# A change to a kernel

A Trainium2 kernel in raw Bass. Each change is traced through the code before it is run; then its result is given, and at the end why.

## The inputs

From the reference program:

~~~python
kernel_name = 'mk_decoder_postln_d1_seqx_r8_cc8c5e'
~~~

The reference program's inputs, by name, type and shape:

~~~text
x: float32 [32, 64, 256]
ctx_2048: float32 [32, 64, 256]
L0_attn_w_project: float32 [768, 256]
L0_attn_w_out: float32 [256, 256]
L0_xattn_Wq: float32 [64, 64]
L0_xattn_bq: float32 [64]
L0_xattn_Wk: float32 [64, 64]
L0_xattn_bk: float32 [64]
L0_xattn_Wv: float32 [64, 64]
L0_xattn_bv: float32 [64]
L0_xattn_Wo: float32 [64, 64]
L0_xattn_bo: float32 [64]
L0_ffn_w1: float32 [1024, 256]
L0_ffn_b1: float32 [1024]
L0_ffn_ln_g: float32 [1024]
L0_ffn_ln_b: float32 [1024]
L0_ffn_w2: float32 [256, 1024]
L0_ffn_b2: float32 [256]
~~~

## The kernel

This version passes the check below. Parts that the changes do not touch are left out, as marked.

~~~python
from contextlib import ExitStack
import numpy as np
import concourse.bass as bass
from concourse import mybir
ALU = mybir.AluOpType
ACT = mybir.ActivationFunctionType
AXL = mybir.AxisListType
F32 = mybir.dt.float32
BF16 = mybir.dt.bfloat16
F16 = mybir.dt.float16
P = 128
D = 256
NPAIR = 16
SEQ = 64
SH, SD = 16, 16
XH, XC = 8, 8
# ... lines 17 to 22 left out
HALF, HH = 64, XH // 2
# ... lines 24 to 30 left out
class Pair:
    def __init__(self, turn, off):
        self.turn, self.off = turn, off
        self.v = 2 * turn + off
        self.p = off % 2
        self.uses = turn + off // 2
        self.ring, self.rounds = off % 3, off // 3
        self.slot, self.laps = off % 4, off // 4
    def plus(self, n):
        return Pair(self.turn, self.off + n)
class Event:
    def __init__(self, sem, steps):
        self.sem, self.steps = sem, steps
    def at(self, pair, step):
        return self.steps * pair.v + step
def build_layer(nc, x, xT, ctx, wpT, woT, xW, xB, rows, w1T, w2T, attn_tables, rotary_tables, out):
    with ExitStack() as outer:
        es = outer
        def sb(name, shape, dt=F32):
            return es.enter_context(nc.sbuf_tensor(name, shape, dt))
        def bank(name, dt=F32):
            return es.enter_context(nc.psum_tensor(name, [P, 2048 // (4 if dt == F32 else 2)], dt))
        def sem(name):
            return es.enter_context(nc.semaphore(name))
        def event(name, steps=1):
            return Event(sem(name), steps)
        rot_tab = sb("rot_tab", [P, 2, D])
        cos, sin = rot_tab[:, 0, :], rot_tab[:, 1, :]
        att_tab = sb("att_tab", [P, P + SEQ + 4])
        ident, mask = att_tab[:, 0:P], att_tab[:, P:P + SEQ]
        kmask = att_tab[:, P + SEQ:P + SEQ + 4]
        identb = sb("identb", [P, P], BF16)
        maskb = sb("maskb", [P, 8, SEQ], BF16)
        wp = sb("wp", [P, 2, 3 * D])
        wout = sb("wout", [P, 2, D])
        xw_all = sb("xw_all", [P, len(XW), P])
# ... lines 67 to 73 stand in the diff
        bvr, b2r = row_tab[:, 0:SEQ], row_tab[:, SEQ:SEQ + D]
        gam, bet, b1r = (row_tab[:, SEQ + D + INNER * k:SEQ + D + INNER * (k + 1)] for k in range(3))
        XALL = sb("XALL", [P, NPAIR, D])
# ... lines 77 to 83 left out
        identh = sb("identh", [P, P], F16)
# ... lines 85 to 90 left out
        g_b = [bank(f"g_b{n}") for n in range(2)]
        ln1 = event("ln1", 7)
        u_sb, ut_ps, u_nrm = event("u_sb", 2), event("ut_ps", 2), event("u_nrm", 4)
        at_ps, at_sb, xo_ps = event("at_ps"), event("at_sb"), event("xo_ps")
        ln2 = event("ln2", 7)
# ... lines 96 to 99 left out
        XT = sb("XT", [P, 2, 2, P])
        C = sb("C", [P, 4, D])
        QK = sb("QK", [P, 4, P])
        KM = sb("KM", [P, 2, 4, P])
        VS = sb("VS", [P, D])
# ... lines 105 to 115 left out
        KA = sb("KA", [P, 6, HH, D], BF16)
        VA = sb("VA", [P, 2, 2, 2, XH, 32])
        MX = sb("MX", [P, 2, 2, HH, 2])
        MR = sb("MR", [64, P], BF16)
        PB = sb("PB", [P, 4, 2, D])
        mx_b = [bank(f"mx_b{n}") for n in range(2)]
# ... lines 122 to 136 stand in the diff
        s_exp, s_sum, s_norm = event("s_exp", 2), event("s_sum", 2), event("s_norm")
        pt_ps, pt_sb = event("pt_ps", 2), event("pt_sb", 2)
        ao_ps, ao_sb, op_ps = event("ao_ps"), event("ao_sb"), event("op_ps")
        ro_ps = {n: event(n + "_ps") for n in "qk"}
        ro_sb = {n: event(n + "_rot", 2) for n in "qk"}
        split = {n: event(n + "_split", 5) for n in "qk"}
        xv_ps, xv_sb = event("xv_ps"), event("xv_sb")
# ... lines 144 to 147 left out
        mx_ps, mx_red = event("mx_ps", 16), event("mx_red", 16)
        mt_ps, mt_sb = event("mt_ps", 2), event("mt_sb", 4)
        e_ps, e_sb, pv = event("e_ps", 16), event("e_sb", 16), event("pv", 8)
# ... lines 151 to 155 left out
        def wait(eng, ev, pair, step):
            eng.wait_ge(ev.sem, ev.at(pair, step))
        def carry_wait():
# ... lines 159 to 164 stand in the diff
            return i.plus(n // 16), n % 16
        def u_transpose(pe, i, b, ps):
            wait(pe, u_sb, i, b + 1)
            for u in range(2):
                for s4 in range(2):
                    q = 2 * u + s4
                    last = nc.tensor.transpose(ps[:, P * q:P * q + P], US[:, s4, P * u:P * u + P], ident)
            last.then_inc(ut_ps.sem, 1)
        def att_transpose(pe, i, ps):
            wait(pe, u_nrm, i, 4)
            for u in range(2):
                last = nc.tensor.transpose(ps[:, P * u:P * u + P], AN[:, u].rearrange("p b c -> p (b c)"), ident)
            last.then_inc(at_ps.sem, 1)
        def x_out_proj(pe, i, ps):
            wait(pe, at_sb, i, 1)
            nc.tensor.matmul(ps[:, 0:D], xw["o"], AT[:, :], start=True, stop=True).then_inc(xo_ps.sem, 1)
# ... lines 181 to 185 left out
        def square_sum(act, i):
# ... lines 187 to 189 left out
            nc.scalar.activation(sqs[:].unsqueeze(1), XALL[:, bass.ds(i.v, 1), :], ACT.Square,
                                 accum_out=sumsq[:, bass.ds(i.v, 1)]).then_inc(s_sq, 1)
        def u_norm(dve, i, b, g):
# ... lines 193 to 202 left out
            nc.vector.tensor_tensor(AN[:, :, b, :].rearrange("p u (h c) -> p u h c", c=XC), sums[:, :, :, 0:XC],
                                    RD[:].rearrange("p (u h) -> p u h", u=2).unsqueeze(3).broadcast_to([P, 2, XH, XC]),
                                    ALU.mult).then_inc(u_nrm.sem, 1)
# ... lines 206 to 223 left out
        def rstd(pool, ev, i, mv, rs):
            wait(pool, ev, i, 3)
            nc.gpsimd.tensor_tensor(rs[:, 0:1], mv[:, 1:2], epsc[:], ALU.add).then_inc(ev.sem, 1)
            wait(pool, ev, i, 4)
            nc.gpsimd.tensor_tensor(rs[:, 1:2], rs[:, 0:1], half[:], ALU.pow).then_inc(ev.sem, 1)
            wait(pool, ev, i, 5)
            nc.gpsimd.tensor_scalar(rs[:, 2:3], mv[:, 0:1], rs[:, 1:2], -1.0, ALU.mult, ALU.mult).then_inc(ev.sem, 1)
        def bodies(eng, body):
            for k in range(-LEAD, NPAIR):
                body(Pair(0, k))
        @block.sync
        def _(sp):
            def load_x(a):
                if has(a, 2):
                    wait(sp, ln1, a.plus(-2), 1)
                sp.dma_start(X[:, a.p, :], x[bass.ds(a.v, 1)].rearrange("o p d -> (o p) d")).then_inc(ld_x[a.p], 16)
            def load_xT(a):
                if has(a, 2):
                    wait(sp, qk_ps, a.plus(-2), 1)
                    wait(sp, vs_ps, a.plus(-2), 1)
                sp.dma_start(XT[:, a.p], xT[bass.ds(a.v, 1)].rearrange("o p k t -> (o p) k t")).then_inc(ld_xT[a.p], 16)
            def load_c(j):
                if has(j, 4):
                    wait(sp, xv_ps, j.plus(-4), 1)
                    wait(sp, ro_ps["k"], j.plus(-4), 1)
                sp.dma_start(C[:, j.slot, :], ctx[bass.ds(j.v, 1)].rearrange("o p d -> (o p) d")).then_inc(ld_c[j.slot], 16)
            def store_parts(n, j):
                if has(j, 2):
                    sp.wait_ge(expand[n][j.plus(-2).ring], NEXPAND * (j.plus(-2).rounds + 1))
                wait(sp, split[n], j, 5)
                dst = parts_hbm[n][j.p].rearrange("t r x -> r t x")
                for slots, parts in (((0, 2), (0, 2)), ((2, 4), (1, 3))) if n == "q" else (((0, 3), (0, 3)), ((3, 4), (1, 2))):
                    sp.dma_start(dst[:, slice(*slots)], part[n][:, slice(*parts)]).then_inc(stored[n][j.p], 16)
            def expand_rows(n, j):
# ... lines 258 to 264 stand in the diff
                    src = parts_hbm[n][j.p].rearrange("t (e c w) x -> e c t (w x)", e=2, c=XC)[e]
                    first = src[:, 0:1].broadcast_to([XC, 3, 2 * HH * D]) if n == "q" else src[:, 0:3]
                    for g, group in enumerate((first, src[:, 1:4])):
                        low = HALF * e + 3 * XC * g
                        sp.dma_start(dst[low:low + 3 * XC, 2 * j.ring:2 * j.ring + 2].rearrange("p b h x -> p (b h x)"),
                                     group).then_inc(expand[n][j.ring], 16)
            def cross_values(a):
                if has(a, 1):
                    wait(sp, ao_ps, a.plus(-1), 1)
                wait(sp, vs_sb, a, 1)
                for b in range(2):
                    src, dst = slice(SEQ * b, SEQ * b + SEQ), slice(SEQ - SEQ * b, 2 * SEQ - SEQ * b)
                    sp.dma_start(VM[dst, b].rearrange("p (j e f) -> p j e f", e=2, f=SD)[:, :, 1 - b],
                                 VS[src, :].rearrange("p (j e f) -> p j e f", e=2, f=SD)[:, :, 1 - b]).then_inc(crossed, 16)
            def max_rows(i, b):
                wait(sp, mt_sb, i, 2 * b + 2)
                for m in range(2):
# ... lines 282 to 290 stand in the diff
            sp.dma_start(rot_tab[:], rotary_tables).then_inc(ld_cross, 16)
            load_xT(p1)
            load_x(p0)
            sp.dma_start(wout[:], woT.rearrange("(k p) n -> p k n", p=P)).then_inc(ld_cross, 16)
            load_c(p1)
            load_x(p1)
            load_c(p2)
# ... lines 298 to 308 stand in the diff
                sp.dma_start(row_tab[:], rows.rearrange("(a n) -> a n", a=1).broadcast_to([P, SEQ + D + 3 * INNER])).then_inc(ld_ffn, 16)
                store_parts("k", p1)
                expand_rows("k", p1)
            def body(i):
# ... lines 313 to 329 left out
                if real(i.plus(5)):
                    load_xT(i.plus(5))
                if i.v == 0:
                    sp.dma_start(w1f[:].rearrange("p (k n) -> p k n", k=2), w1T.rearrange("(k p) n -> p k n", p=P)).then_inc(ld_ffn, 16)
                    sp.dma_start(w2f[:].rearrange("p (k n) -> p k n", k=8), w2T.rearrange("(k p) n -> p k n", p=P)).then_inc(ld_ffn, 16)
# ... lines 335 to 337 left out
            bodies(sp, body)
        @block.tensor
        def _(pe):
            last_read = {}
            def use(bank, ev, pair, step):
                if bank.name in last_read:
# ... lines 344 to 360 stand in the diff
            def scores(a):
                for r in range(2):
                    ps = use(g_b[r], sc_sub, a, 4 - r)
# ... lines 364 to 370 stand in the diff
                                                    QK[HALF * r:HALF * r + HALF, c, SEQ * b:SEQ * b + SEQ],
                                                    KM[HALF * r:HALF * r + HALF, c, :, SEQ * b:SEQ * b + SEQ],
                                                    start=False, stop=True, skip_group_check=True)
                last.then_inc(sc_ps.sem, 1)
            def transpose_p(a):
                wait(pe, s_norm, a, 1)
                for g in range(2):
                    ps = use(g_b[2 - g], pt_sb, a, g + 1)
                    for j in range(4):
                        h = 2 * (4 * g + j)
                        last = nc.tensor.transpose(ps[:, P * j:P * j + P],
                                                   SP[:, h:h + 2, :].rearrange("p h s -> p (h s)"), ident)
                    last.then_inc(pt_ps.sem, 1)
            def self_pv(a):
                ps = use(g_b[2], ao_sb, a, 1)
                wait(pe, pt_sb, a, 2)
                wait(pe, vs_sb, a, 3)
                pe.wait_ge(crossed, 32 * (a.v + 1))
                for j in range(8):
                    for b in range(2):
                        col = P * (j // 4) + SEQ * b
                        last = nc.tensor.matmul(ps[32 * (j % 4):32 * (j % 4) + 32, col:col + SEQ],
# ... lines 393 to 395 left out
            def out_proj(a):
                ps = use(g_b[1], ln1, a, 1)
# ... lines 398 to 401 left out
            def rotary_proj(n, bank, j):
                pe.wait_ge(ld_cross, NCROSS)
                if n == "q":
                    wait(pe, ln1, j, 7)
                    src = XALL[:, j.v, :]
                else:
                    pe.wait_ge(ld_c[j.slot], 16 * (j.laps + 1))
                    src = C[:, j.slot, :]
                ps = use(bank, ro_sb[n], j, 2)
                nc.tensor.matmul(ps[:, 0:D], xw[n + "A"], src, start=True, stop=True)
                nc.tensor.matmul(ps[:, D:2 * D], xw[n + "B"], src, start=True, stop=True).then_inc(ro_ps[n].sem, 1)
            def xv_proj(v):
                pe.wait_ge(ld_c[v.slot], 16 * (v.laps + 1))
                ps = use(g_b[1], xv_sb, v, 1)
# ... lines 416 to 419 left out
            def max_ready(i, n):
                if n == 0:
                    pe.wait_ge(expand["q"][i.ring], NEXPAND * (i.rounds + 1))
                    pe.wait_ge(expand["k"][i.ring], NEXPAND * (i.rounds + 1))
# ... lines 424 to 437 left out
            def max_transpose(i, b, g):
                ps = use(g_b[g], mt_sb, i, 2 * b + 2)
# ... lines 440 to 442 left out
            def exp_ready(i, n):
                b = n // 8
                if n % 8 == 0:
                    pe.wait_ge(mrow[i.ring][b], NMROW * (i.rounds + 1))
                if has(i, 1) or n >= 2:
                    pe.wait_ge(e_sb.sem, 16 * i.v + n - 1)
            def exp_head(i, n, k):
                b, s4, sc, low = n // 8, (n // 4) % 2, (n // 2) % 2, HALF * (n % 2)
                h = 2 * s4 + k
                m = nc.tensor.matmul(e_b[n % 2][:, D * k:D * k + D],
                                     KA[low:low + K_EXP, 2 * i.ring + b, h, P * sc:P * sc + P],
                                     QA[low:low + K_EXP, 2 * i.ring + b, h, :], start=True, stop=True)
# ... lines 455 to 467 left out
                                            VA[:, i.p, sc, b, 4 * s4 + j, :], PB[:, (2 * m + j % 2) % 4, j // 2, :],
                                            start=sc == 0, stop=sc == 1)
                last.then_inc(pv.sem, 1)
# ... lines 471 to 481 stand in the diff
                    ahead, n = tile_at(i, s + AHEAD)
                    if real(ahead):
                        max_ready(ahead, n)
# ... lines 485 to 488 left out
                    if real(ahead):
                        max_head(ahead, n, 1)
                    if real(i):
# ... lines 492 to 519 stand in the diff
                        u_transpose(pe, i, 0, use(g_b[1], u_nrm, i, 2))
                    if s == 13 and real(a):
                        self_pv(a)
                    if s == 13 and i.v == 13:
                        weight_total(2)
                    if s == 15 and real(a):
                        out_proj(a)
                    if s and s % 2 == 0 and real(i):
# ... lines 528 to 570 stand in the diff
                part_r = SP[:].rearrange("p (c r k) s -> p c r (k s)", c=2, r=2)[:, :, r]
                nc.scalar.activation(part_r, part_r, ACT.Exp, scale=SD ** -0.5).then_inc(s_exp.sem, 1)
            def pt_copy(a):
                for g in range(2):
# ... lines 575 to 577 left out
                    nc.scalar.activation(PT[:, 4 * g:4 * g + 4, :].rearrange("p j t -> p (j t)"),
                                         g_b[2 - g][:, :], ACT.Copy).then_inc(pt_sb.sem, 1)
            def ao_copy(a):
# ... lines 581 to 583 left out
                nc.scalar.activation(AO[:].rearrange("p c t -> p (c t)"), g_b[2][:, 0:D], ACT.Copy).then_inc(ao_sb.sem, 1)
            def mt_copy(i, b, g):
                wait(act, mt_ps, i, b + 1)
                before = i.plus(b - 1)
                if b == 1 or has(i, 1):
                    act.wait_ge(mrow[before.ring][1 - b], NMROW * (before.rounds + 1))
                nc.scalar.activation(MR[0:16, :], g_b[g][0:16, 0:P], ACT.Copy, scale=-1.0).then_inc(mt_sb.sem, 1)
            def exp_tile(i, n):
# ... lines 592 to 594 left out
                nc.scalar.activation(PB[:, n % 4].rearrange("p e t -> p (e t)"), e_b[n % 2][:, :], ACT.Exp,
                                     scale=XC ** -0.5).then_inc(e_sb.sem, 1)
            def u_copy(i, b):
# ... lines 598 to 602 left out
                nc.scalar.activation(US[:].rearrange("p s t -> p (s t)"), u_b[:, :], ACT.Copy).then_inc(u_sb.sem, 1)
            def norm1(a):
                wait(act, ln1, a, 6)
                nc.scalar.activation(XALL[:, a.v, :], Y1[:], ACT.Identity, bias=rs1[:, 2:3], scale=rs1[:, 1:2]).then_inc(ln1.sem, 1)
            def xv_copy(v):
# ... lines 608 to 610 left out
                act.wait_ge(s_ones, 1)
                nc.scalar.activation(VA[:, v.p].rearrange("p s b h c -> p (s b) h c")[:, :, :, 0:XC],
                                     g_b[1][:, 0:D].rearrange("p (q h c) -> p q h c", q=4, h=XH),
                                     ACT.Copy).then_inc(xv_sb.sem, 1)
            def weight_sum(k):
                act.wait_ge(ld_ffn, 48)
                nc.scalar.activation((w1q, w2q)[k][:].rearrange("p k n -> p (k n)"), (w1f, w2f)[k][:], ACT.Abs,
# ... lines 618 to 643 stand in the diff
                    if real(i):
                        exp_tile(i, s)
                    if s == 0 and real(prev):
# ... lines 647 to 661 stand in the diff
                        u_copy(i, 0)
                    if s == 9 and real(nxt):
                        mt_copy(nxt, 0, 0)
                    if s == 12 and real(a):
                        pt_copy(a)
                    if s == 13 and real(prev):
                        norm2(act, prev)
# ... lines 669 to 675 stand in the diff
                        weight_sum((s - 7) // 2)
                    if i.v == 14 and s in (1, 3):
                        weight_round((s - 1) // 2)
# ... lines 679 to 691 stand in the diff
                              ALU.mult).then_inc(s_norm.sem, 1)
        def split_parts(eng, ops, n, j):
            ev = split[n]
            wait(eng, ro_sb[n], j, 2)
            a, b = rot[n][:, 0, :], rot[n][:, 1, :]
            ops.tensor_tensor(full[n][:], a, b, ALU.add).then_inc(ev.sem, 1)
            if has(j, 1):
                eng.wait_ge(stored[n][1 - j.p], NSTORE * (j.plus(-1).uses + 1))
            s0, s1, s2 = PART_SLOT[n]
            ops.tensor_tensor(part[n][:, s0, :], a, b, ALU.add).then_inc(ev.sem, 1)
            wait(eng, ev, j, 2)
            ops.tensor_tensor(part[n][:, s1, :], full[n][:], part[n][:, s0, :], ALU.subtract).then_inc(ev.sem, 1)
            wait(eng, ev, j, 3)
            ops.tensor_tensor(full[n][:], full[n][:], part[n][:, s0, :], ALU.subtract).then_inc(ev.sem, 1)
            wait(eng, ev, j, 4)
            ops.tensor_tensor(part[n][:, s2, :], full[n][:], part[n][:, s1, :], ALU.subtract).then_inc(ev.sem, 1)
        @block.vector
        def _(dve):
            def row_max(a, r):
                if r == 1:
                    wait(dve, sc_ps, a, 1)
                nc.vector.tensor_reduce(smax[:].rearrange("p (c r k) -> p c r k", c=2, r=2)[:, :, r],
                                        g_b[r][:, :].rearrange("p (c k s) -> p c k s", c=2, s=SEQ),
                                        AXL.X, ALU.max).then_inc(sc_sub.sem, 1)
            def minus_max(a, r):
                wait(dve, sc_sub, a, 2 - r)
                if r == 1 and has(a, 1):
                    wait(dve, pt_ps, a.plus(-1), 2)
                nc.vector.tensor_tensor(SP[:].rearrange("p (c r k) s -> p c r k s", c=2, r=2)[:, :, r],
                                        g_b[r][:, :].rearrange("p (c k s) -> p c k s", c=2, s=SEQ),
                                        smax[:].rearrange("p (c r k) -> p c r k", c=2, r=2)[:, :, r].unsqueeze(3)
                                        .broadcast_to([P, 2, 4, SEQ]), ALU.subtract).then_inc(sc_sub.sem, 1)
# ... lines 724 to 740 left out
            def rotate(n, bank, j):
                wait(dve, ro_ps[n], j, 1)
                if has(j, 1):
                    wait(dve, split[n], j.plus(-1), 2)
                for m, tab in ((0, cos), (1, sin)):
                    nc.vector.scalar_tensor_tensor(out=rot[n][:, m, :], in0=bank[:, D * m:D * m + D],
                                                   scalar=xb[n + "AB"[m]], in1=tab[:],
                                                   op0=ALU.add, op1=ALU.mult).then_inc(ro_sb[n].sem, 1)
            def max_tile(i, n):
# ... lines 750 to 753 left out
                nc.vector.tensor_reduce(MX[:, b, e, 2 * q:2 * q + 2, u],
                                        mx_b[n % 2][:, :].rearrange("p (e s) -> p e s", e=2),
                                        AXL.X, ALU.max).then_inc(mx_red.sem, 1)
            def mt_low(i, b, g):
                wait(dve, mt_sb, i, 2 * b + 1)
                nc.vector.scalar_tensor_tensor(out=MR[32:48, :], in0=g_b[g][0:16, 0:P], scalar=-1.0, in1=MR[0:16, :],
                                               op0=ALU.mult, op1=ALU.subtract).then_inc(mt_sb.sem, 1)
# ... lines 761 to 767 left out
                    nc.vector.tensor_scalar(q[:].rearrange("p k n -> p (k n)"), w[:], -1.0, None, ALU.max).then_inc(s_wclip[k], 1)
            def weight_scale():
                dve.wait_ge(s_wtot, 1)
# ... lines 771 to 780 stand in the diff
            def body(i):
                prev, nxt, j, a = i.plus(-1), i.plus(1), i.plus(2), i.plus(3)
                for s in range(16):
                    ahead, n = tile_at(i, s + AHEAD)
                    if real(ahead):
# ... lines 786 to 806 stand in the diff
                    if s == 13 and real(i):
                        u_norm(dve, i, 0, 1)
# ... lines 809 to 814 left out
                    if s in (5, 9) and i.v == 14:
                        weight_clip(0, s // 4 - 1)
# ... lines 817 to 842 stand in the diff
        def _(pool):
            for t, v in ((epsc, EPS), (half, -0.5)):
                nc.gpsimd.memset(t[:], v).then_inc(s_init, 1)
            nc.gpsimd.memset(VM[:], 0.0).then_inc(s_init, 1)
# ... lines 847 to 870 stand in the diff
                    self_norm(pool, nc.gpsimd, a)
                if real(prev):
                    rstd(pool, ln2, prev, mv2, rs2)
                if real(a):
                    split_parts(pool, nc.gpsimd, "k", a)
# ... lines 876 to 892 left out
        qb, qt_ps, qt_sb = event("qb"), event("qt_ps"), event("qt_sb")
        f_ps, f_sb, silu, xb2 = event("f_ps"), event("f_sb"), event("silu"), event("xb2")
        gelu, hn, rh, shift = event("gelu"), event("hn", 4), event("rh"), event("shift")
        zs, zg, yn, ymax, sqr = event("zs"), event("zg"), event("yn"), event("ymax"), event("sqr")
        ms, rq, fac = event("ms"), event("rq"), event("fac", 4)
        qd, q2_ps, q2_sb, z_ps = event("qd"), event("q2_ps"), event("q2_sb"), event("z_ps")
        zn, rz, zshift, on = event("zn", 4), event("rz"), event("zshift"), event("on")
# ... lines 900 to 962 left out
        def _(pool):
            def power(out, base):
                return nc.gpsimd.tensor_tensor(out, base, halves[:, 0:1], ALU.pow)
            def turn(t):
# ... lines 967 to 980 left out
                if i := pair_at(t, 3):
                    wait(pool, zs, i, 1)
                    nc.gpsimd.tensor_tensor(H[:, i.v, :], H[:, i.v, :], gam, ALU.mult).then_inc(zg.sem, 1)
                if z:
# ... lines 985 to 987 left out
                    nc.gpsimd.tensor_scalar(O[:, z.p, :], Z[:, z.ring, :], rsz[:, z.p, 1:2], rsz[:, z.p, 2:3],
                                            ALU.mult, ALU.add).then_inc(on.sem, 1)
# ... lines 990 to 994 left out
            for n in range(NPAIR):
                wait(pool, qb, Pair(0, n), 1)
# ... lines 997 to 1000 left out
        def _(pe):
# ... lines 1002 to 1031 left out
            pe.wait_ge(s_tab, 3)
# ... lines 1033 to 1041 left out
        def _(dve):
# ... lines 1043 to 1045 left out
            def factors(cols, n):
                c = cols
                nc.vector.tensor_scalar(sumsq[:, c], sumsq[:, c], 1.0 / D, EPS, ALU.mult, ALU.add).then_inc(s_pow, 1)
# ... lines 1049 to 1057 left out
            def quantise(i):
                if has(i, 2):
                    wait(dve, qt_ps, i.plus(-2), 1)
                nc.vector.tensor_scalar(QB[:, i.p, :], XALL[:, i.v, :], mul1[:, i.v:i.v + 1], ROUND16,
                                        ALU.mult, ALU.add).then_inc(qb.sem, 1)
            def first_bias(i):
# ... lines 1064 to 1066 left out
                nc.vector.scalar_tensor_tensor(out=YB[:, i.p, :], in0=f_b[i.p][:], scalar=deq1[:, i.v:i.v + 1],
                                               in1=b1r, op0=ALU.mult, op1=ALU.add).then_inc(f_sb.sem, 1)
            def turn(t):
                f, i, j, z = pair_at(t, 5), pair_at(t, 1), pair_at(t, 4), pair_at(t, 7)
                if f:
                    wait(dve, sqr, f, 1)
                    nc.vector.scalar_tensor_tensor(out=sc[:, f.v, 2:3], in0=sc[:, f.v, 0:1], scalar=1.0 / INNER, in1=epsc[:],
                                                   op0=ALU.mult, op1=ALU.add).then_inc(ms.sem, 1)
# ... lines 1075 to 1080 left out
                if s := pair_at(t, 2):
                    wait(dve, rh, s, 1)
                    nc.vector.scalar_tensor_tensor(out=rsh[:, s.p, 2:3], in0=mvh[:, s.p, 0:1], scalar=-1.0, in1=rsh[:, s.p, 1:2],
                                                   op0=ALU.mult, op1=ALU.mult).then_inc(shift.sem, 1)
# ... lines 1085 to 1087 left out
                if o := pair_at(t, 8):
                    wait(dve, rz, o, 1)
                    nc.vector.scalar_tensor_tensor(out=rsz[:, o.p, 2:3], in0=mvz[:, o.p, 0:1], scalar=-1.0, in1=rsz[:, o.p, 1:2],
                                                   op0=ALU.mult, op1=ALU.mult).then_inc(zshift.sem, 1)
                if f:
                    wait(dve, rq, f, 1)
                    nc.vector.tensor_scalar(sc[:, f.v, 4:5], sc[:, f.v, 1:2], sc[:, f.v, 3:4], 1e-5,
                                            ALU.mult, ALU.max).then_inc(fac.sem, 1)
                if i:
                    wait(dve, hn, i, 3)
                    nc.vector.tensor_tensor(rsh[:, i.p, 0:1], mvh[:, i.p, 1:2], epsc[:], ALU.add).then_inc(hn.sem, 1)
# ... lines 1099 to 1104 left out
                if z:
# ... lines 1106 to 1109 left out
                    nc.vector.scalar_tensor_tensor(out=Z[:, z.ring, :], in0=z_b[z.p][:, 0:D], scalar=sc[:, z.v, 7:8],
                                                   in1=XALL[:, z.v, :], op0=ALU.mult, op1=ALU.add).then_inc(zn.sem, 1)
                if f:
                    wait(dve, fac, f, 2)
                    nc.vector.scalar_tensor_tensor(out=sc[:, f.v, 6:7], in0=sc[:, f.v, 5:6], scalar=127.0, in1=sc[:, f.v, 3:4],
                                                   op0=ALU.mult, op1=ALU.mult).then_inc(fac.sem, 1)
                    nc.vector.scalar_tensor_tensor(out=sc[:, f.v, 7:8], in0=sc[:, f.v, 4:5], scalar=1.0 / 127.0, in1=wmean[:, 1:2],
                                                   op0=ALU.mult, op1=ALU.mult).then_inc(fac.sem, 1)
                if z:
                    wait(dve, zn, z, 1)
                    nc.vector.bn_stats(stz[:, z.p, :], Z[:, z.ring, :]).then_inc(zn.sem, 1)
# ... lines 1121 to 1124 left out
                if z:
# ... lines 1126 to 1130 left out
                    nc.vector.tensor_tensor(rsz[:, z.p, 0:1], mvz[:, z.p, 1:2], epsc[:], ALU.add).then_inc(zn.sem, 1)
# ... lines 1132 to 1147 left out
        def _(sp):
            for n in range(NPAIR):
                j = Pair(0, n)
                wait(sp, on, j, 1)
                sp.dma_start(out[j.v], O[:, j.p, :]).then_inc(st_o[j.p], 16)
            for p in range(2):
                sp.wait_ge(st_o[p], 16 * (NPAIR // 2))
def kernel(x, ctx_2048, L0_attn_w_project, L0_attn_w_out, L0_xattn_Wq, L0_xattn_bq, L0_xattn_Wk, L0_xattn_bk,
# ... lines 1156 to 1174 left out
    kmask = (np.arange(P)[:, None] % HALF) // SD == np.arange(4)[None, :]
# ... lines 1176 to 1207 left out
~~~

## The check

Each version is built for the chip and then run in the instruction-level simulator with its race detector on. The run must end, and the outputs must be finite and agree with the reference within bounds. A version can fail by a data race, a semaphore race, a deadlock, NaN or inf, wrong values, a read of memory that it has not written, or a refusal by the build. The simulator fills memory that was never written with NaN and refuses most reads of bytes that still belong to an earlier tile. The race detector takes semaphore waits and drains, with what follows from them, as order. Queue order serves between TensorE's matmuls and transposes, except in the row-tile case below; on another engine it does not order a compute instruction's write after an earlier compute instruction's read, whatever the distance. It also counts as data races, when nothing orders them, two engines on one PSUM bank and 32-partition quadrant, reads included; two matmuls from different row tiles of one tiling mode into one bank and quadrant; and two Pool instructions in which different Q7 cores both read or both write the same 16 partitions, the cores being counted from each operand's start partition. A wait on an engine's compute instruction covers its earlier compute instructions. Most reads of SBUF or PSUM bytes last written under another tensor's name are refused, padding included.

## Change 1, to the kernel above

~~~diff
--- before.py
+++ after.py
@@ -67,7 +67,7 @@
         xw = {n: xw_all[:, k, :] for k, n in enumerate(XW)}
         xb_all = sb("xb_all", [P, len(XBIAS)])
         xb = {n: xb_all[:, k:k + 1] for k, n in enumerate(XBIAS)}
-        half, epsc, unused = sb("half", [P, 1]), sb("epsc", [P, 1]), sb("unused", [P, 1])
+        half, epsc, unused, warm = sb("half", [P, 1]), sb("epsc", [P, 1]), sb("unused", [P, 1]), sb("warm", [P, 1])
         w1f, w2f = sb("w1f", [P, 2 * INNER]), sb("w2f", [P, 8 * D])
         w1q, w2q = sb("w1q", [P, 2, INNER], BF16), sb("w2q", [P, 8, D], BF16)
         row_tab = sb("row_tab", [P, SEQ + D + 3 * INNER])
@@ -122,15 +122,15 @@
         e_b = [bank(f"e_b{n}") for n in range(2)]
         u_b = bank("u_b")
         g_b.append(bank("g_b2"))
-        ld_wp, ld_att, ld_cross, ld_ffn = sem("ld_wp"), sem("ld_att"), sem("ld_cross"), sem("ld_ffn")
-        s_init, s_pad, s_tab = sem("s_init"), sem("s_pad"), sem("s_tab")
+        ld_wp, ld_wv, ld_att, ld_cross, ld_ffn = sem("ld_wp"), sem("ld_wv"), sem("ld_att"), sem("ld_cross"), sem("ld_ffn")
+        s_init, s_pad, s_tab = sem("s_init"), [sem(f"s_pad{r}") for r in range(3)], sem("s_tab")
         NCROSS = 16 * 4
         s_ones, s_late = sem("s_ones"), sem("s_late")
-        NINIT, NPAD = 3, 6
+        NINIT, NLATE = 3, 5
         ld_x = [sem(f"ld_x{p}") for p in range(2)]
         ld_xT = [sem(f"ld_xT{p}") for p in range(2)]
         ld_c = [sem(f"ld_c{p}") for p in range(4)]
-        qk_ps, qk_sb, km = event("qk_ps"), event("qk_sb"), event("km", 2)
+        qk_ps, qk_sb, km = event("qk_ps"), event("qk_sb"), [event(f"km{c}") for c in range(2)]
         vs_ps, vs_sb = event("vs_ps"), event("vs_sb", 3)
         crossed = sem("crossed")
         sc_ps, sc_sub = event("sc_ps"), event("sc_sub", 4)
@@ -159,6 +159,8 @@
             nc.vector.tensor_copy(unused[:], half[:])
         def real(pair):
             return 0 <= pair.v < NPAIR
+        def fresh(pair):
+            return real(pair) and pair.v > 2
         def has(pair, back):
             return not isinstance(pair.v, int) or pair.v >= back
         def tile_at(i, n):
@@ -258,7 +260,7 @@
                 if has(j, 3):
                     wait(sp, e_ps, j.plus(-3), 16)
                 elif n == "k":
-                    sp.wait_ge(s_pad, 2 * j.ring + 2)
+                    sp.wait_ge(s_pad[j.ring], 2)
                 sp.wait_ge(stored[n][j.p], NSTORE * (j.uses + 1))
                 dst = {"q": QA, "k": KA}[n]
                 for e in range(2):
@@ -282,9 +284,9 @@
                     sp.dma_start(QA[ROW_M + m:ROW_M + m + HALF + 1:HALF, 2 * i.ring + b].rearrange("e h (u t) -> e (h u) t", u=2),
                                  MR[32 * m:32 * m + 16, :]).then_inc(mrow[i.ring][b], 16)
             p0, p1, p2, p3 = (Pair(0, a) for a in range(4))
-            sp.dma_start(wp[:], wpT.rearrange("(k p) n -> p k n", p=P)).then_inc(ld_wp, 16)
-            load_xT(p0)
-            sp.dma_start(att_tab[:], attn_tables).then_inc(ld_att, 16)
+            wpk = wpT.rearrange("(k p) n -> p k n", p=P)
+            sp.dma_start(wp[:, :, 0:2 * D], wpk[:, :, 0:2 * D]).then_inc(ld_wp, 16)
+            sp.dma_start(wp[:, :, 2 * D:3 * D], wpk[:, :, 2 * D:3 * D]).then_inc(ld_wv, 16)
             load_c(p0)
             sp.dma_start(xw_all[:], xW).then_inc(ld_cross, 16)
             sp.dma_start(xb_all[:], xB).then_inc(ld_cross, 16)
@@ -298,11 +300,11 @@
             load_c(p3)
             def prologue():
                 cross_values(p0)
+                load_xT(p2)
                 store_parts("k", p0)
                 expand_rows("k", p0)
                 cross_values(p1)
                 load_x(p2)
-                load_xT(p2)
                 store_parts("q", p0)
                 expand_rows("q", p0)
                 load_xT(p3)
@@ -344,17 +346,17 @@
                     pe.wait_ge(*last_read[bank.name])
                 last_read[bank.name] = (ev.sem, ev.at(pair, step))
                 return bank
-            def qk_proj(a):
+            def qk_proj(a, bank):
                 pe.wait_ge(ld_xT[a.p], 16 * (a.uses + 1))
-                ps = use(g_b[2], qk_sb, a, 1)
+                ps = use(bank, qk_sb, a, 1)
                 for c in range(4):
                     for k in range(2):
                         last = nc.tensor.matmul(ps[:, P * c:P * c + P], wp[:, k, P * c:P * c + P],
                                                 XT[:, a.p, k, :], start=k == 0, stop=k == 1)
                 last.then_inc(qk_ps.sem, 1)
-            def v_proj(a):
+            def v_proj(a, bank):
                 pe.wait_ge(ld_xT[a.p], 16 * (a.uses + 1))
-                ps = use(g_b[0], vs_sb, a, 3)
+                ps = use(bank, vs_sb, a, 3)
                 for k in range(2):
                     last = nc.tensor.matmul(ps[:, 0:D], XT[:, a.p, k, :], wp[:, k, 2 * D:3 * D], start=k == 0, stop=k == 1)
                 last.then_inc(vs_ps.sem, 1)
@@ -364,7 +366,7 @@
                     nc.tensor.matmul(ps[:, :], identb[:], maskb[:].rearrange("p h s -> p (h s)"),
                                      start=True, stop=False, skip_group_check=True)
                 for c in range(2):
-                    wait(pe, km, a, c + 1)
+                    wait(pe, km[c], a, 1)
                     for r in range(2):
                         for b in range(2):
                             last = nc.tensor.matmul(g_b[r][SEQ * b:SEQ * b + SEQ, D * c:D * c + D],
@@ -471,11 +473,9 @@
             def weight_total(g):
                 use(g_b[g], Event(s_wq, 0), Pair(0, 0), 1)
                 pe.wait_ge(s_wabs, 2)
-                pe.wait_ge(s_late, 5)
+                pe.wait_ge(s_late, NLATE)
                 nc.tensor.matmul(g_b[g][:, 0:2], ones[:], wsum[:], start=True, stop=True).then_inc(s_wtot, 1)
             pe.wait_ge(ld_wp, 16)
-            pe.wait_ge(s_tab, 2)
-            pe.wait_ge(s_init, NINIT)
             def body(i):
                 prev, nxt, j, a = i.plus(-1), i.plus(1), i.plus(2), i.plus(3)
                 for s in range(16):
@@ -492,28 +492,28 @@
                         exp_head(i, s, 1)
                     if s == 0 and real(prev):
                         pv_quad(prev, 7)
-                    if s == 1 and real(a):
-                        qk_proj(a)
+                    if s == 1 and fresh(a):
+                        qk_proj(a, g_b[2])
                     if s == 2 and real(i):
                         max_transpose(i, 1, 0)
-                    if s == 2 and real(j):
+                    if s == (2 if i.v >= 0 else 5) and real(j):
                         rotary_proj("q", g_b[1], j)
                     if s == 3 and real(prev):
                         u_transpose(pe, prev, 1, use(g_b[2], u_nrm, prev, 4))
-                    if s == 4 and real(a):
+                    if s == 4 and fresh(a):
                         scores(a)
                     if s == 5 and real(prev):
                         att_transpose(pe, prev, use(g_b[2], at_sb, prev, 1))
                     if s == 7 and real(nxt):
                         xv_proj(nxt)
-                    if s == 9 and real(a):
+                    if s == 9 and fresh(a):
                         rotary_proj("k", g_b[2], a)
                     if s == 9 and real(prev):
                         x_out_proj(pe, prev, use(g_b[1], ln2, prev, 1))
                     if s == 10 and real(nxt):
                         max_transpose(nxt, 0, 0)
                     if s == 12 and real(i.plus(4)):
-                        v_proj(i.plus(4))
+                        v_proj(i.plus(4), g_b[0])
                     if s == 12 and real(a):
                         transpose_p(a)
                     if s == 13 and real(i):
@@ -528,43 +528,50 @@
                         pv_quad(i, s // 2 - 1)
             def prologue():
                 p0, p1, p2 = (Pair(0, n) for n in range(3))
-                v_proj(p0)
-                qk_proj(p0)
-                rotary_proj("k", g_b[2], p0)
+                qk_proj(p0, g_b[2])
+                pe.wait_ge(ld_wv, 16)
+                v_proj(p0, mx_b[0])
+                rotary_proj("k", e_b[0], p0)
+                pe.wait_ge(s_tab, 2)
                 scores(p0)
-                qk_proj(p1)
+                qk_proj(p1, g_b[2])
+                pe.wait_ge(s_init, NINIT)
                 transpose_p(p0)
                 self_pv(p0)
-                v_proj(p1)
                 out_proj(p0)
                 scores(p1)
-                rotary_proj("q", g_b[2], p0)
-                rotary_proj("k", g_b[2], p1)
+                v_proj(p1, mx_b[0])
+                rotary_proj("q", mx_b[1], p0)
+                rotary_proj("k", e_b[1], p1)
+                qk_proj(p2, g_b[2])
                 transpose_p(p1)
                 self_pv(p1)
                 out_proj(p1)
-                v_proj(p2)
+                scores(p2)
+                v_proj(p2, e_b[0])
+                rotary_proj("k", e_b[1], p2)
             prologue()
             bodies(pe, body)
             pv_quad(Pair(0, NPAIR - 1), 7)
         @block.scalar
         def _(act):
-            def qk_copy(a):
+            def qk_copy(a, bank):
                 wait(act, qk_ps, a, 1)
                 if has(a, 1):
                     wait(act, sc_ps, a.plus(-1), 1)
-                    wait(act, km, a.plus(-1), 2)
-                nc.scalar.activation(QK[:].rearrange("p c t -> p (c t)"), g_b[2][:, :], ACT.Copy).then_inc(qk_sb.sem, 1)
-            def v_copy(a):
+                    for c in range(2):
+                        wait(act, km[c], a.plus(-1), 1)
+                nc.scalar.activation(QK[:].rearrange("p c t -> p (c t)"), bank[:, :], ACT.Copy).then_inc(qk_sb.sem, 1)
+            def v_copy(a, bank):
                 wait(act, vs_ps, a, 1)
                 if has(a, 1):
                     act.wait_ge(crossed, 32 * a.v)
                     wait(act, ao_ps, a.plus(-1), 1)
-                nc.scalar.activation(VS[:], g_b[0][:, 0:D], ACT.Copy).then_inc(vs_sb.sem, 1)
+                nc.scalar.activation(VS[:], bank[:, 0:D], ACT.Copy).then_inc(vs_sb.sem, 1)
                 for b in range(2):
                     rows = slice(SEQ * b, SEQ * b + SEQ)
                     nc.scalar.activation(VM[rows, b].rearrange("p (j e f) -> p j e f", e=2, f=SD)[:, :, b],
-                                         g_b[0][rows, 0:D].rearrange("p (j e f) -> p j e f", e=2, f=SD)[:, :, b],
+                                         bank[rows, 0:D].rearrange("p (j e f) -> p j e f", e=2, f=SD)[:, :, b],
                                          ACT.Copy).then_inc(vs_sb.sem, 1)
             def self_exp(a, r):
                 wait(act, sc_sub, a, 4 - r)
@@ -618,26 +625,32 @@
                                      accum_out=wsum[:, k:k + 1]).then_inc(s_wabs, 1)
             def weight_round(k):
                 act.wait_ge(s_wq, 2)
-                act.wait_ge(s_late, 5)
+                act.wait_ge(s_late, NLATE)
                 nc.scalar.activation((w1f, w2f)[k][:], (w1f, w2f)[k][:], ACT.Identity, bias=rnd[:],
                                      scale=winv[:, k:k + 1]).then_inc(s_wround, 1)
+            act.dma_start(XT[:, 0], xT[0]).then_inc(ld_xT[0], 16)
+            act.dma_start(att_tab[:], attn_tables).then_inc(ld_att, 16)
             act.wait_ge(s_init, NINIT)
+            nc.scalar.activation(warm[:], half[:], ACT.Exp)
             def prologue():
                 p0, p1, p2 = (Pair(0, n) for n in range(3))
-                v_copy(p0)
-                qk_copy(p0)
+                qk_copy(p0, g_b[2])
+                v_copy(p0, mx_b[0])
                 self_exp(p0, 1)
                 self_exp(p0, 0)
-                qk_copy(p1)
+                qk_copy(p1, g_b[2])
                 pt_copy(p0)
                 ao_copy(p0)
-                v_copy(p1)
+                norm1(p0)
                 self_exp(p1, 1)
                 self_exp(p1, 0)
-                norm1(p0)
+                v_copy(p1, mx_b[0])
+                qk_copy(p2, g_b[2])
                 pt_copy(p1)
                 ao_copy(p1)
-                v_copy(p2)
+                v_copy(p2, e_b[0])
+                self_exp(p2, 1)
+                self_exp(p2, 0)
             def body(i):
                 prev, nxt, j, a = i.plus(-1), i.plus(1), i.plus(2), i.plus(3)
                 for s in range(16):
@@ -647,15 +660,15 @@
                         u_copy(prev, 1)
                     if s == 0 and real(j):
                         norm1(j)
-                    if s == 0 and real(a):
-                        qk_copy(a)
+                    if s == 0 and fresh(a):
+                        qk_copy(a, g_b[2])
                     if s == 1 and real(i):
                         mt_copy(i, 1, 0)
                     if s == 5 and real(prev):
                         at_copy(act, prev, 2)
                     if s == 7 and real(nxt):
                         xv_copy(nxt)
-                    if s == 7 and real(a):
+                    if s == 7 and fresh(a):
                         self_exp(a, 1)
                         self_exp(a, 0)
                     if s == 8 and real(i):
@@ -669,7 +682,7 @@
                     if s == 13 and real(a):
                         ao_copy(a)
                     if s == 15 and real(i.plus(4)):
-                        v_copy(i.plus(4))
+                        v_copy(i.plus(4), g_b[0])
                     if s == 15 and real(prev):
                         square_sum(act, prev)
                     if i.v == 13 and s in (7, 9):
@@ -679,13 +692,16 @@
             prologue()
             bodies(act, body)
             u_copy(Pair(0, NPAIR - 1), 1)
-        def k_mask(pool, a):
-            wait(pool, qk_sb, a, 1)
-            for c in range(2):
-                if has(a, 1):
-                    wait(pool, sc_ps, a.plus(-1), 1)
-                nc.gpsimd.tensor_tensor(KM[:, c], QK[:, 2 + c, :].unsqueeze(1).broadcast_to([P, 4, P]),
-                                        kmask.unsqueeze(2).broadcast_to([P, 4, P]), ALU.mult).then_inc(km.sem, 1)
+        def k_mask(eng, ops, a, c, ev):
+            wait(eng, qk_sb, a, 1)
+            if has(a, 1):
+                wait(eng, sc_ps, a.plus(-1), 1)
+            ops.tensor_tensor(KM[:, c], QK[:, 2 + c, :].unsqueeze(1).broadcast_to([P, 4, P]),
+                      kmask.unsqueeze(2).broadcast_to([P, 4, P]), ALU.mult).then_inc(ev[c].sem, 1)
+        def ones_rows(ops, r):
+            for e in range(2):
+                ops.memset(KA[HALF * e + 32:HALF * e + 64, 2 * r:2 * r + 2].rearrange("p a h t -> p (a h t)"),
+                           1.0).then_inc(s_pad[r], 1)
         def self_norm(eng, ops, a):
             wait(eng, s_sum, a, 2)
             ops.tensor_tensor(SP[:], SP[:], srec[:].unsqueeze(2).broadcast_to([P, SH, SEQ]),
@@ -771,10 +787,6 @@
                 nc.vector.tensor_scalar(wmean[:], g_b[2][:, 0:2], 1.0 / (D * INNER), 1e-5, ALU.mult, ALU.max).then_inc(s_wq, 1)
                 dve.wait_ge(s_wq, 1)
                 nc.vector.reciprocal(winv[:], wmean[:]).then_inc(s_wq, 1)
-            def ones_rows(r):
-                for e in range(2):
-                    nc.vector.memset(KA[HALF * e + 32:HALF * e + 64, 2 * r:2 * r + 2].rearrange("p a h t -> p (a h t)"),
-                                     1.0).then_inc(s_pad, 1)
             dve.wait_ge(ld_att, 16)
             nc.vector.tensor_copy(identb[:], ident).then_inc(s_tab, 1)
             nc.vector.tensor_copy(maskb[:], mask.unsqueeze(1).broadcast_to([P, 8, SEQ])).then_inc(s_tab, 1)
@@ -786,21 +798,23 @@
                         max_tile(ahead, n)
                     if s == 2 and real(i):
                         mt_low(i, 1, 0)
-                    if s == 2 and real(j):
+                    if s == (2 if i.v >= 0 else 5) and real(j):
                         rotate("q", g_b[1], j)
                     if s == 3 and real(prev):
                         u_norm(dve, prev, 1, 2)
-                    if s == 4 and real(a):
+                    if s == 4 and fresh(a):
                         row_max(a, 1)
                         row_max(a, 0)
                         minus_max(a, 1)
-                    if s == 7 and real(a):
+                    if s == 7 and fresh(a):
                         minus_max(a, 0)
                     if s == 9 and real(a):
                         self_sum(a)
+                    if s == 9 and real(a) and not fresh(a):
+                        rotate("k", e_b[1], a)
                     if s == 10 and real(nxt):
                         mt_low(nxt, 0, 0)
-                    if s == 10 and real(a):
+                    if s == 10 and fresh(a):
                         rotate("k", g_b[2], a)
                     if s == 10 and real(prev):
                         norm2_stats(dve, prev, 1)
@@ -817,26 +831,30 @@
                     if s in (3, 7) and i.v == 15:
                         weight_clip(1, s // 4)
             def prologue():
-                p0, p1 = Pair(0, 0), Pair(0, 1)
-                ones_rows(0)
+                p0, p1, p2 = (Pair(0, n) for n in range(3))
+                k_mask(dve, nc.vector, p0, 0, km)
                 row_max(p0, 1)
                 row_max(p0, 0)
-                rotate("k", g_b[2], p0)
                 minus_max(p0, 1)
                 minus_max(p0, 0)
-                ones_rows(1)
+                rotate("k", e_b[0], p0)
                 self_sum(p0)
+                self_norm(dve, nc.vector, p0)
+                ones_rows(nc.vector, 1)
                 norm1_stats(p0)
                 row_max(p1, 1)
                 row_max(p1, 0)
                 minus_max(p1, 1)
                 minus_max(p1, 0)
-                rotate("q", g_b[2], p0)
+                rotate("q", mx_b[1], p0)
+                split_parts(dve, nc.vector, "q", p0)
                 self_sum(p1)
-                rotate("k", g_b[2], p1)
-                ones_rows(2)
-                nc.vector.tensor_copy(identh[:], ident).then_inc(s_tab, 1)
+                rotate("k", e_b[1], p1)
                 norm1_stats(p1)
+                row_max(p2, 1)
+                row_max(p2, 0)
+                minus_max(p2, 1)
+                minus_max(p2, 0)
             prologue()
             bodies(dve, body)
         @block.gpsimd
@@ -847,24 +865,33 @@
             nc.gpsimd.memset(VA[:], 1.0).then_inc(s_ones, 1)
             for t, v in ((ones, 1.0), (halves, -0.5), (rnd, ROUND), (rnd16, ROUND16), (nrnd16, -OFF16)):
                 nc.gpsimd.memset(t[:], v).then_inc(s_late, 1)
+            pool.wait_ge(s_ones, 1)
+            pool.wait_ge(s_late, NLATE)
+            pool.wait_ge(s_init, NINIT)
+            ones_rows(nc.gpsimd, 0)
+            pool.wait_ge(s_pad[0], 2)
             pool.wait_ge(ld_att, 16)
-            pool.wait_ge(s_init, NINIT)
             def prologue():
-                p0, p1 = Pair(0, 0), Pair(0, 1)
-                k_mask(pool, p0)
+                p0, p1, p2 = (Pair(0, n) for n in range(3))
+                k_mask(pool, nc.gpsimd, p0, 1, km)
                 split_parts(pool, nc.gpsimd, "k", p0)
-                self_norm(pool, nc.gpsimd, p0)
-                k_mask(pool, p1)
+                for c in range(2):
+                    k_mask(pool, nc.gpsimd, p1, c, km)
+                wait(pool, km[1], p1, 1)
+                ones_rows(nc.gpsimd, 2)
+                pool.wait_ge(s_pad[2], 2)
                 rstd(pool, ln1, p0, mv1, rs1)
-                split_parts(pool, nc.gpsimd, "q", p0)
                 self_norm(pool, nc.gpsimd, p1)
+                for c in range(2):
+                    k_mask(pool, nc.gpsimd, p2, c, km)
                 split_parts(pool, nc.gpsimd, "k", p1)
             def body(i):
                 prev, j, a = i.plus(-1), i.plus(2), i.plus(3)
                 if real(j):
                     rstd(pool, ln1, j, mv1, rs1)
-                if real(a):
-                    k_mask(pool, a)
+                if fresh(a):
+                    for c in range(2):
+                        k_mask(pool, nc.gpsimd, a, c, km)
                 if real(j):
                     split_parts(pool, nc.gpsimd, "q", j)
                 if real(a):
~~~

### Trace

**Step 1. Hunks in order.**
- New SBUF tile `warm` [P,1].
- New semaphore `ld_wv`; `s_pad` becomes three semaphores; `NPAD` goes, `NLATE = 5` comes; `km` becomes two one-step events.
- New `fresh(pair)`: real and `v > 2`.
- `expand_rows` waits `s_pad[j.ring] >= 2`.
- SP: `wp` load split over `ld_wp` and `ld_wv`; `load_xT(p0)` and the `att_tab` load leave SP.
- SP prologue: `load_xT(p2)` moves earlier.
- `qk_proj`, `v_proj` take a bank.
- `scores` waits `km[c]`.
- `weight_total` uses `NLATE`; the PE waits on `s_tab` and `s_init` move into the prologue.
- PE body: `fresh` guards; `rotary_proj("q")` at s=5 when `i.v < 0`.
- PE prologue: reordered; uses `mx_b[0]`, `mx_b[1]`, `e_b[0]`, `e_b[1]`; takes on p2 work.
- ACT: `qk_copy`, `v_copy` take a bank; two DMAs; an `Exp` into `warm`; prologue reordered; `fresh` guards.
- `k_mask` per `c` and engine; `ones_rows` shared.
- DVE body: guards; `rotate("k", e_b[1], a)` at s=9 for a non-fresh `a`.
- DVE prologue: reordered; `nc.vector.tensor_copy(identh[:], ident).then_inc(s_tab, 1)` is removed.
- Pool: new waits, `ones_rows` 0 and 2, prologue, guard.

**Step 2. The removed `identh` copy.** What goes with this line? One write of `identh` and one increment of `s_tab`.
- Printed increments before the change: `identb` copy (1), `maskb` copy (2), `identh` copy (3).
- Printed increments after the change: `identb` and `maskb` only. The diff adds no `then_inc(s_tab` line in any hunk.
- Waits on `s_tab`: `pe.wait_ge(s_tab, 2)` in the first block, and `pe.wait_ge(s_tab, 3)` in the last TensorE block, which the diff does not touch.
- The constant 3 matches the three printed increments of the passing code. A fourth increment elsewhere that nothing orders would have let the wait for 3 be met by different sets of increments, so the count likely resolves to three before and two after.
- `s_tab` ends at 2, and `pe.wait_ge(s_tab, 3)` is never met. The final stores wait on `on`, downstream of the second-phase matmuls, so the run cannot end.
- `identh` also loses its printed writer, but the wait stands in front of TensorE's later work. Lines 1002 to 1031 and 1033 to 1041 are left out. The hang comes only after the first block, so faults there would be met earlier; they are traced next.

**Step 3. SP and ACT loads.** `ld_xT[0]` gets 16 from the ACT DMA and `qk_proj(p0)` waits for 16. `load_xT(p2)` waits on `qk_ps` and `vs_ps` of p0 before reusing slot 0, and those follow the first 16. `qk_proj` reads `wp` columns 0:512 after `ld_wp`; `v_proj` reads 512:768 after `pe.wait_ge(ld_wv, 16)`. `att_tab` readers on DVE and Pool wait on `ld_att`. PE reads `ident` first in `transpose_p(p0)`, after `s_tab >= 2`, which follows `ld_att`. `warm` is written from `half` after `act.wait_ge(s_init, NINIT)`.

**Step 4. `s_pad`.** Ring 0 comes from Pool, ring 1 from DVE, ring 2 from Pool, two increments each. `expand_rows("k", j)` for j = 0, 1, 2 waits for 2 on its own ring. The two memsets start at partitions 32 and 96. Counted from each start, cores 0 and 1 write partitions 32 to 63 in one and 96 to 127 in the other, so the sets are disjoint. Against full-width neighbours: `s_ones`, `s_late >= 5`, `s_init` precede ring 0 and `s_pad[0] >= 2` follows it. `wait(pool, km[1], p1, 1)` precedes ring 2, covering the earlier `split_parts` and `k_mask`, and `s_pad[2] >= 2` follows.

**Step 5. `km`.** With one step, `at(pair, 1) = v + 1`. `km[0]`: DVE for p0, Pool from p1 onward. Can Pool's increment stand in for DVE's? `k_mask(pool, p1, 0)` waits `sc_ps` of p0, which follows `wait(pe, km[0], p0, 1)`. No. DVE and Pool write `KM[:, 0]` and `KM[:, 1]`, different bytes. `qk_copy(p1)` waits both `km[c]` of p0 before overwriting `QK`.

**Step 6. Banks in the PE prologue.** `use` waits for the previous reader of each bank.
- `g_b[2]`: qk p0, qk p1, `transpose_p(p0)`, `self_pv(p0)`, qk p2, `transpose_p(p1)`, `self_pv(p1)`. ACT order is `qk_copy(p0)`, `qk_copy(p1)`, `pt_copy(p0)`, `ao_copy(p0)`, `qk_copy(p2)`, `pt_copy(p1)`, `ao_copy(p1)`, which matches.
- `mx_b[0]`: v p0 then v p1, with `vs_sb` step 3 of p0 between.
- `e_b[0]`: rotary k p0, then `v_proj(p2)` waits `ro_sb["k"]` = 2.
- `e_b[1]`: rotary k p1, then p2 waits `ro_sb["k"]` = 4, which DVE's `rotate("k", e_b[1], p1)` gives.
- Later use without `use`: `exp_head` for i = 0 writes `e_b`. Earlier on PE, `self_pv(p2)` waits `vs_sb` step 3 of p2 and `transpose_p(p2)` waits `s_norm`. `max_ready` waits `expand["k"]` and `expand["q"]` of p0, which follows `rotate("q", mx_b[1], p0)`. `self_pv(p1)` covers the last read of `mx_b[0]`.
- The read of `e_b[1]` by `rotate("k", e_b[1], a)` at i = -1, s = 9: PE's `out_proj(p2)` and `rotary_proj("q", p2)` depend on `ln1` of p2, set by later DVE work. `wait(pe, ln1, j, 7)` comes at i = 0, s = 2, after `exp_head(0, 1)` writes `e_b[1]`. `max_transpose(nxt, 0, 0)` at s = 10 depends on `mx_red` waits that are left out. `exp_ready` waits `mrow`, fed by `max_rows` after `mt_sb` = 2, which `mt_low` raises on DVE at s = 10, after the rotate at s = 9. That wait closes the hazard.

**Step 7. Cycles in the prologues.** `LEAD` is left out; the prologues leave p2's tail to the body, which fits a first trip i = -1 with a = p2.
- PE `scores(p1)` needs `km` p1: Pool, after `split_parts("k", p0)`, which needs DVE's `rotate("k", p0)`; all are upstream.
- PE `rotary_proj("q", p0)` needs `ln1` = 7: DVE `norm1_stats(p0)`, Pool `rstd`, ACT `norm1(p0)`, placed before `self_exp(p1)`. It needs only `out_proj(p0)`.
- `qk_proj(p2)` needs `load_xT(p2)`, behind `cross_values(p0)` on SP, which needs `v_copy(p0)`.
- `v_copy(p1)` waits `crossed >= 32` and `ao_ps` p0, both earlier. `self_pv(p1)` needs `cross_values(p1)`, behind `expand_rows("k", p0)`, which needs `s_pad[0]` and `split["k"]` p0.
- Pool `k_mask(p2)` follows `self_norm(p1)` and needs `qk_copy(p2)`, issued by ACT before `pt_copy(p1)`.
- `rotate("k", p2)` waits `split["k"]` p1 step 2 from Pool's prologue.
No cycle shows in these lines.

**Step 8. Increments shared between engines.** `s_norm`: DVE for p0, Pool for p1; p1's needs `s_sum` p1, later on DVE. `split["q"]`: DVE for p0, Pool for p1, which waits `ro_sb["q"]` p1, later on DVE's queue, and `stored`. `SP` reuse by `minus_max(p2, 1)` waits `pt_ps` p1. These hold.

**Step 9. Weighing.** The first block shows no certain race; the riskiest new access, the `e_b[1]` read at s = 9, is closed through `mrow`. The fault certain on every schedule is Step 2: `s_tab` stops at 2 while `pe.wait_ge(s_tab, 3)` remains. The forecast is a hang at that wait.

Verdict before the run: it deadlocks (chance of passing: 4 in 100).

### Result

The version deadlocked.

~~~text
DeadlockException: Deadlock detected!
simulate(): machine quiescent with 17 timeline(s) still parked — deadlock:
  core 0 I-8199: parked on SemWait { wait: SyncWait { sync_type: semaphore, id: 104, ant_name: Some("at_ps"), wait_mode: sem_ge_imm, wait_value: Some(16), wait_reg: None }, receive_overhead_ns: 4 }
  core 0 I-8492: parked on SemWait { wait: SyncWait { sync_type: semaphore, id: 107, ant_name: Some("ln2"), wait_mode: sem_ge_imm, wait_value: Some(108), wait_reg: None }, receive_overhead_ns: 35 }
  core 0 I-8736: parked on SemWait { wait: SyncWait { sync_type: semaphore, id: 119, ant_name: Some("s_tab"), wait_mode: sem_ge_imm, wait_value: Some(3), wait_reg: None }, receive_overhead_ns: 12 }
[cut]
~~~

## Trying a fix

Step 2 of the trace found this fault. I-8736 is parked on `s_tab` for 3, which is `pe.wait_ge(s_tab, 3)`; `at_ps` 16 and `ln2` 108 are the tail of pair 15 behind it, and the list is cut. The repair restores the `identh` copy with its increment.

~~~diff
--- before.py
+++ after.py
@@ -851,4 +851,5 @@
                 self_sum(p1)
                 rotate("k", e_b[1], p1)
+                nc.vector.tensor_copy(identh[:], ident).then_inc(s_tab, 1)
                 norm1_stats(p1)
                 row_max(p2, 1)
~~~

The third increment meets the wait for 3 and `identh` is written again. At this place VectorE has already waited for `sc_ps` of p0, which follows TensorE's `pe.wait_ge(s_tab, 2)`, so the increment is ordered after that wait. `ident` is loaded, as `ld_att` was awaited. The copy takes no new space. What remains is a second fault that the hang hid, in the lines behind `pe.wait_ge(s_tab, 3)`. Chance of passing: 88 in 100.

The patched version passed the check.

The pass confirms that the missing `s_tab` increment was the fault; the patched version was not run on a chip. The restored copy cures the fault, adds no wait and gives up only the removal of that copy. Any place in the VectorE prologue after `row_max(p0, 1)` would likely do. In the cause, "the tail of pair 15 behind it" rests on left-out lines: the values fit pair 15, but the link to the TensorE wait is not printed.

## Why change 1 failed

By the code, a `wait_ge` passes only once the increments reach its value. Before the change, the VectorE copy into `identh` supplied the last of them and the data under the same semaphore, so the wait for 3 could be met and, once it was, `identh` had been written; the lines that read `identh` are left out. A chip would hang too (not run): the Trainium skill, "Debugging Trainium Hangs", lists unsatisfiable semaphore waits as a cause of hangs.

The trace in hindsight. Step 2 decided it. The message settles its inference that no left-out line supplies the third increment. Its unwritten `identh` is gone from the patched version.

Step 6, "`out_proj(p2)` and `rotary_proj("q", p2)` depend on `ln1` of p2", is false for `out_proj`: `use` waits for the bank's previous reader and records `ln1` for the next user.

Step 7, "It needs only `out_proj(p0)`", is false: Pool's `rstd` for p0 also stands behind `k_mask` of p1, which waits `qk_sb` of p1. That wait closes no cycle, since ACT issues `qk_copy(p1)` before `norm1(p0)`.

Step 2's link to `on` and Step 7's first trip rested on left-out lines. The patched version's pass settles the outcome of Steps 3 to 8 for the checker alone.

To carry over. When a change deletes or moves lines, list every deleted `then_inc` line that does not reappear, and recount that semaphore's total against all waits on it, including those in later blocks that the diff does not touch.
